# Decoder layer: recurrent-memory attention, masked cross-attention and a gated feed-forward

A Trainium2 kernel in raw Bass, and a series of changes to it. Each change is traced through the code, then its result is given.

The kernel computes one decoder layer over 16 time steps and 128 rows, with separate programs for SP, PE, ACT, Pool and DVE ordered by explicit semaphores. For each of four chunks of four heads, PE projects queries and keys into the two `pj` banks, ACT, DVE and Pool build positive features in a ring of three `KQ` slots, and PE forms Gram blocks in `pg` that are copied to `DG`, sent to DRAM and loaded back as `gh`. DVE solves a triangular system per chunk in `gm`, `yt` and `am`; SP sends `am` through DRAM into `mb`, PE applies it to the values and projects the result, and DVE adds that to `xn`. Cross-attention then runs step by step with scores in `pg`, transposed probabilities in `pa` and weighted values in `pj`, and a gated feed-forward closes the layer. Each use of a `pj` bank is numbered by `USE`, announced on `pj_full` and released on `pj_free`.

## The inputs

The reference program's inputs, by name, type and shape:

~~~text
x: float32 [16, 128, 128]
ctx_1024: float32 [16, 128, 128]
fside_BxSxS2_0: float32 [16, 128, 128]
mask_BxS2_ik0: int32 [16, 128]
L0_attn_w_qkvb: float32 [3088, 128]
L0_attn_w_o: float32 [128, 1024]
L0_attn_ln_g: float32 [128]
L0_attn_ln_b: float32 [128]
L0_xattn_WQ_w: float32 [128, 128]
L0_xattn_WQ_b: float32 [128]
L0_xattn_WK_w: float32 [128, 128]
L0_xattn_WK_b: float32 [128]
L0_xattn_WV_w: float32 [128, 128]
L0_xattn_WV_b: float32 [128]
L0_xattn_WO_w: float32 [128, 128]
L0_xattn_WO_b: float32 [128]
L0_ffn_w_gate: float32 [512, 128]
L0_ffn_w_up: float32 [512, 128]
L0_ffn_w_down: float32 [128, 512]
~~~

## The kernel

This version passes the check below. Parts that the changes do not touch are left out, as marked.

~~~python
from contextlib import ExitStack
import concourse.bass as bass
import numpy as np
from concourse import mybir
ALU = mybir.AluOpType
ACT = mybir.ActivationFunctionType
AX_X = mybir.AxisListType.X
F32 = mybir.dt.float32
BF16 = mybir.dt.bfloat16
I32 = mybir.dt.int32
P = 128
T = 16
NB = 128
D = 128
H = 16
DH = 64
HC = 4
NC = H // HC
NP = HC // 2
T1 = T + 1
B4 = 4
B8 = 8
NQ = NB // B4
QN = NQ // 4
NG = NB // B8
BT = B4 * T
KBW = B4 * 2 * T1
KQW = 2 * BT + KBW
RING = 3
RUN = HC * T1
PIECES = ((0, 3), (3, 3), (6, 2))
DK = D // H
DV = DK + 1
FF = 512
LN_EPS = 1e-5
MEM_EPS = 1e-5
MEM_SCALE = 1.0 / float(np.sqrt(DH))
NEG = -1.0e9
ROUND = 12582912.0
# ... lines 40 to 58 left out
def row_broadcast(dram, n):
    return bass.AP(tensor=dram.tensor, offset=0, ap=[[0, P], [1, n]])
def decoder_layer(nc, x, ctxT, fside, mask, maskT, wk, wq, wv, wbeta, wo, ln_g, ln_b,
                  xwq, xwk, xwv, xwo, xbq, xbk, xbv, xbo, wgate, wup, wdown, ident, sel, tri, out):
    USE = psum_uses()
    with ExitStack() as stack:
        def sb(name, shape, dt=F32):
            return stack.enter_context(nc.sbuf_tensor(name, shape, dt))
        def ps(name, shape):
            return stack.enter_context(nc.psum_tensor(name, shape, F32))
        def sem(name):
            return stack.enter_context(nc.semaphore(name))
        gram_dram = nc.dram_tensor("gram_scratch", (NC, 2, NB, T, RUN), F32, kind="Internal").ap()
        mem_dram = nc.dram_tensor("mem_scratch", (NC, NB, T, HC * T), F32, kind="Internal").ap()
# ... lines 73 to 100 left out
        KQ = ra_[:, 0:RING * QN * KQW].rearrange("p (u q w) -> p u q w", u=RING, q=QN)
        DG = ra_[:, RING * QN * KQW:].rearrange("p (u q b h s) -> p u q b h s", u=2, q=QN, b=B4, s=T1)
# ... lines 103 to 114 left out
        V = sb("V", [P, NG, HC * DH])
# ... lines 116 to 118 left out
        QP = [ot[:, 0, :, :], ot[:, 1, :, :]] + [
# ... lines 120 to 142 left out
        hq = rl[:, 0, :].bitcast(BF16).rearrange("p (a n) -> p a n", a=2)
        hT = rl[:, 1, :].bitcast(BF16).rearrange("p (a n) -> p a n", a=2)
        hqs = sb("hqs", [P, 2, 4])
        pj = ps("pj", [P, 2, 512])
        pg = ps("pg", [P, 4, 512])
        pa = ps("pa", [P, 2, 512])
        def bank(use):
            return pj[:, USE[use] % 2, :]
        x_in = [sem(f"x_in{g}") for g in range(4)]
        wqk_in = sem("wqk_in")
        w_in = sem("w_in")
        id_in = sem("id_in")
        c_in = sem("c_in")
        xw_in = sem("xw_in")
        ctx_in = sem("ctx_in")
        fw_in = sem("fw_in")
        bias_in = sem("bias_in")
        pj_full = sem("pj_full")
        pj_free = [sem("pj_free0"), sem("pj_free1")]
# ... lines 162 to 205 left out
        def keys_apart(e, slot, q):
            return (KQ[64 * e:64 * e + 64, slot, q, 2 * BT:KQW]
                    .rearrange("p q (b h s) -> p q b h s", b=B4, h=2)[:, :, :, e, :])
        def gram_copy(m, p, piece):
            q0, nq = PIECES[piece]
            g = 3 * (NP * m + p) + piece
            return (DG[:, m % 2, q0:q0 + nq, :, 2 * p:2 * p + 2, :].rearrange("p q b h s -> p (q b) (h s)"),
                    pg[:, g % 4, 0:nq * KBW].rearrange("p (r w) -> p r w", w=2 * T1))
        def drained(eng, use):
            eng.wait_ge(pj_free[USE[use] % 2], USE[use] // 2 + 1)
        def filled(eng, use):
            eng.wait_ge(pj_full, USE[use] + 1)
        block = stack.enter_context(nc.Block())
        @block.sync
        def _(sp):
            x_v = x.rearrange("t b d -> b t d")
            for g in range(4):
                sp.dma_start(xs[:, 4 * g:4 * g + 4, :], x_v[:, 4 * g:4 * g + 4, :]).then_inc(x_in[g], 16)
            sp.dma_start(id_s[:, :], ident).then_inc(id_in, 16)
            sp.dma_start(wb_s[:, :], wbeta).then_inc(wqk_in, 16)
            sp.dma_start(wqk_s[:, :, 0, :], wq).then_inc(wqk_in, 16)
            sp.dma_start(wqk_s[:, :, 1, :], wk).then_inc(wqk_in, 16)
            sp.dma_start(wv_s[:, :], wv).then_inc(w_in, 16)
            sp.dma_start(wo_s[:, :, :], wo).then_inc(w_in, 16)
            sp.dma_start(tri_s[:, :, :, :].rearrange("p a t s -> p (a t s)"),
                         row_broadcast(tri, 2 * T * T)).then_inc(c_in, 16)
            for n, r in enumerate((ln_g, ln_b, xbv, xbo)):
                sp.dma_start(rows[:, n, :], row_broadcast(r, D)).then_inc(c_in, 16)
            sp.dma_start(cols[:, 0:1], xbq).then_inc(c_in, 16)
            sp.dma_start(cols[:, 1:2], xbk).then_inc(c_in, 16)
            sp.dma_start(sel_s[:, :], sel).then_inc(c_in, 16)
            sp.dma_start(mcol_i[:, :], maskT).then_inc(c_in, 16)
            for w_s, w in ((xwq_s, xwq), (xwk_s, xwk), (xwv_s, xwv), (xwo_s, xwo)):
                sp.dma_start(w_s[:, :], w).then_inc(xw_in, 16)
            def send_matrices(c):
                sp.wait_ge(mt_ready, c + 1)
                sp.dma_start(mem_dram[c].rearrange("b s f -> b (s f)"),
                             am[:, :, :, :].rearrange("p s h t -> p (s h t)")).then_inc(mt_sent, 16)
                sp.wait_ge(mt_sent, 16 * (c + 1))
                if c >= 1:
                    sp.wait_ge(apply_full, 4 * NP * c)
                else:
                    sp.wait_ge(mb_zero, 1)
                for b in range(B8):
                    lo = T * b
                    sp.dma_start(mb[lo:lo + T, :, b, :],
                                 mem_dram[c].rearrange("(g b) s f -> b s g f", b=B8)[b]).then_inc(mb_in, 16)
            for c in range(NC):
                for n in range(4):
                    m = 4 * c + n
                    for e in range(2):
                        sp.wait_ge(gram_ev[e], 3 * (m + 1))
                    for a in range(2):
                        for b in range(B4):
                            lo = 64 * a + T * b
                            sp.dma_start(gram_dram[c, a].rearrange("(q b) t f -> b t q f", b=B4)[b, :, QN * n:QN * n + QN],
                                         DG[lo:lo + T, m % 2, :, b, :, :].rearrange("p q h s -> p q (h s)"),
                                         ).then_inc(dg_sent[m % 2], 16)
                    if c >= 1 and n == 2:
                        send_matrices(c - 1)
                for e in range(2):
                    sp.wait_ge(dg_sent[e], 256 * (c + 1))
                if c >= 1:
                    sp.wait_ge(mt_ready, c)
                for a in range(2):
                    sp.dma_start(gh[:, a, :, :, :].rearrange("p t h s -> p (t h s)"),
                                 gram_dram[c, a].rearrange("b t f -> b (t f)")).then_inc(gh_in, 16)
                if c == NC - 1:
                    filled(sp, ("qk", NC - 1, 3, NP - 1, 1))
                    sp.dma_start(ctx_s, ctxT).then_inc(ctx_in, 16)
                    sp.dma_start(bias_s, fside.rearrange("t q k -> q t k")).then_inc(bias_in, 16)
                    sp.dma_start(mrow.rearrange("p t k -> p (t k)").bitcast(I32),
                                 row_broadcast(mask, T * NB)).then_inc(bias_in, 16)
            send_matrices(NC - 1)
            sp.wait_ge(apply_full, 4 * NP * NC)
            sp.dma_start(wgu_f[:, 0, :], wgate).then_inc(fw_in, 16)
            sp.dma_start(wgu_f[:, 1, :], wup).then_inc(fw_in, 16)
            sp.dma_start(wd_f[:, :, :], wdown).then_inc(fw_in, 16)
            out_v = out.rearrange("t b d -> b t d")
            for g in range(4):
                for t in range(4 * g, 4 * g + 4):
                    drained(sp, ("down", t))
                sp.dma_start(out_v[:, 4 * g:4 * g + 4, :], xs[:, 4 * g:4 * g + 4, :]).then_inc(out_sent, 16)
            sp.wait_ge(out_sent, 64)
        @block.tensor
        def _(pe):
            def take(use):
                n = USE[use]
                if n >= 2:
                    pe.wait_ge(pj_free[n % 2], n // 2)
                return bank(use)
            def turn_rows(kind, round_, g, dt_bank=None):
                pe.wait_ge(xn_ready, 4 * round_ + g + 1)
                o = take((kind, g))
                for j in range(4):
                    mm = nc.tensor.transpose(o[:, 128 * j:128 * j + 128], xn[:, 4 * g + j, :], id_s[:, :])
                mm.then_inc(pj_full, 1)
            pe.wait_ge(id_in, 16)
            for g in range(4):
                turn_rows("xT", 0, g)
            for g in range(4):
                drained(pe, ("xT", g))
            pe.wait_ge(wqk_in, 48)
            o = take(("beta",))
            for t in range(T):
                mm = nc.tensor.matmul(o[:, H * t:H * t + H], xT[:, t::T], wb_s[:, :], start=True, stop=True)
            mm.then_inc(pj_full, 1)
            def project_qk(c, n, p):
                for a in range(2):
                    nc.tensor.matmul(take(("qk", c, n, p, a)), wqk_s[:, NP * c + p, a, :],
                                     xT[:, 512 * n:512 * n + 512], start=True, stop=True).then_inc(pj_full, 1)
            def grams(c, n, p):
                m = 4 * c + n
                u = NP * m + p
                pe.wait_ge(kq_ready, 2 * (u + 1))
                pe.wait_ge(kb_ready, 2 * (u + 1))
                kqu = KQ[:, u % RING]
                for k, (q0, nq) in enumerate(PIECES):
                    g = 3 * u + k
                    if g >= 4:
                        pe.wait_ge(gram_ev[g % 2], g // 2 - 1)
                    for j in range(nq):
                        mm = nc.tensor.matmul(pg[:, g % 4, KBW * j:KBW * j + KBW], kqu[:, q0 + j, 0:2 * BT],
                                              kqu[:, q0 + j, 2 * BT:KQW], start=True, stop=True)
                    mm.then_inc(gram_full, 1)
            def project_v(c):
                pe.wait_ge(w_in, 32)
                for n in range(8):
                    o = take(("v", c, n))
                    for j in range(2):
                        g = 2 * n + j
                        mm = nc.tensor.matmul(o[:, 256 * j:256 * j + 256], xT[:, 128 * g:128 * g + 128],
                                              wv_s[:, 256 * c:256 * c + 256], start=True, stop=True)
                    mm.then_inc(pj_full, 1)
            def apply_memory(c):
                pe.wait_ge(mb_in, 128 * (c + 1))
                for n in range(8):
                    drained(pe, ("v", c, n))
                for p in range(NP):
                    for r in range(4):
# ... lines 346 to 348 left out
                        for j in range(4):
                            for k in range(2):
                                h = 2 * p + k
                                mm = nc.tensor.matmul(
                                    pa[64 * k:64 * k + 64, i % 2, 128 * j:128 * j + 128],
                                    V[:, 4 * r + j, DH * h:DH * h + DH],
                                    mb[:, 4 * r + j, :, T * h:T * h + T], start=True, stop=True)
                        mm.then_inc(apply_full, 1)
            def project_out(c):
                pe.wait_ge(apply_ev, 4 * NP * (c + 1))
                for g in range(4):
                    o = take(("wo", c, g))
                    for j in range(4):
                        for p in range(NP):
                            mm = nc.tensor.matmul(o[:, 128 * j:128 * j + 128], ot[:, p, 4 * g + j, :],
                                                  wo_s[:, NP * c + p, :], start=(p == 0), stop=(p == NP - 1))
                    mm.then_inc(pj_full, 1)
            for c in range(NC + 1):
                if c < NC:
# ... lines 368 to 373 left out
                else:
                    pe.wait_ge(ctx_in, 16)
                    pe.wait_ge(xw_in, 64)
                    for n in range(4):
                        nc.tensor.matmul(take(("xk", n)), xwk_s[:, :], ctx_s[:, 512 * n:512 * n + 512],
                                         start=True, stop=True).then_inc(pj_full, 1)
                if c >= 1:
                    project_v(c - 1)
                    apply_memory(c - 1)
                    project_out(c - 1)
            for n in range(4):
                o = take(("xv", n))
                for j in range(4):
                    t = 4 * n + j
                    mm = nc.tensor.matmul(o[:, 128 * j:128 * j + 128], ctx_s[:, 128 * t:128 * t + 128],
                                          xwv_s[:, :], start=True, stop=True)
                mm.then_inc(pj_full, 1)
            for g in range(4):
                turn_rows("x1T", 1, g)
            for g in range(4):
                drained(pe, ("x1T", g))
                nc.tensor.matmul(take(("xq", g)), xwq_s[:, :], xT[:, 512 * g:512 * g + 512],
                                 start=True, stop=True).then_inc(pj_full, 1)
            for n in range(4):
                drained(pe, ("xk", n))
            for i in range(T + 2):
                def scores(j):
                    if i >= 1:
                        pe.wait_ge(t_exp, 4 * (i - 1) + j + 1)
                    nc.tensor.matmul(pg[:, j, :], QP[j][:, i, :], Kb[:, i, :, :],
                                     start=True, stop=True).then_inc(s_full, 1)
                def turn_probs(j):
                    n = 4 * (i - 1) + j
                    pe.wait_ge(p_norm, n + 1)
                    if n >= 2:
                        pe.wait_ge(pt_ev[j % 2], n // 2)
                    for h in range(4):
                        mm = nc.tensor.transpose(pa[:, j % 2, 128 * h:128 * h + 128],
                                                 tt[:, (i - 1) % 2, 4 * j + h, :], id_s[:, :])
                    mm.then_inc(pt_full, 1)
                def weigh_values(j):
                    t = i - 1
                    o = take(("pv", t)) if j == 0 else bank(("pv", t))
                    pe.wait_ge(pt_ev[j % 2], (4 * t + j) // 2 + 1)
                    for h in range(4 * j, 4 * j + 4):
                        mm = nc.tensor.matmul(o[:, 0:128], vp[:, t % 2, h, :], pt[:, j, 128 * (h % 4):128 * (h % 4) + 128],
                                              start=(h == 0), stop=(h == H - 1))
                    return mm
                here, before = i < T, 1 <= i <= T
                if here:
                    if i % 4 == 0:
                        for e in range(2):
                            pe.wait_ge(qp_ready[e], 2 * (i // 4 + 1))
                    scores(0)
                    scores(1)
                if i >= 2:
                    t = i - 2
                    o = take(("xo", t))
                    drained(pe, ("pv", t))
                    nc.tensor.matmul(o[:, 0:128], o2T[:, t % 2, :], xwo_s[:, :],
                                     start=True, stop=True).then_inc(pj_full, 1)
                if before:
                    turn_probs(0)
                    turn_probs(1)
                if here:
                    scores(2)
                    scores(3)
                if before:
                    pe.wait_ge(vp_ready, i)
                    weigh_values(0)
                    turn_probs(2)
                    weigh_values(1)
                    turn_probs(3)
                    weigh_values(2)
                    weigh_values(3).then_inc(pj_full, 1)
            pe.wait_ge(wsum_ready, 1)
            pe.wait_ge(ones_set, 2)
            nc.tensor.matmul(pg[:, 3, 0:3], ones[:, :], wsum[:, :], start=True, stop=True).then_inc(s_full, 1)
            pe.wait_ge(wq_ready, 1)
            for g in range(4):
                pe.wait_ge(fx_ready, g + 1)
                o = take(("x2T", g))[:, 0:256].bitcast(BF16)
                for j in range(4):
                    mm = nc.tensor.transpose(o[:, 128 * j:128 * j + 128], xqb[:, j, :], id_b[:, :])
                mm.then_inc(pj_full, 1)
            for i in range(T + 2):
                if i < T:
# ... lines 461 to 464 left out
                    for k in range(2):
                        mm = nc.tensor.matmul(pg[:, 2 * (i % 2) + k, :], xqT[:, i, :], wgu_b[:, k, :],
                                              start=True, stop=True)
                    mm.then_inc(gu_full, 1)
                if 1 <= i <= T:
                    t = i - 1
# ... lines 471 to 474 left out
                    for k in range(4):
                        mm = nc.tensor.transpose(o[:, 128 * k:128 * k + 128],
                                                 hq[:, t % 2, 128 * k:128 * k + 128], id_b[:, :])
                    mm.then_inc(hT_full, 1)
                if i >= 2:
                    t = i - 2
                    pe.wait_ge(hT_ready, t + 1)
                    o = take(("down", t))
                    for k in range(4):
                        mm = nc.tensor.matmul(o[:, 0:128], hT[:, t % 2, 128 * k:128 * k + 128], wd_b[:, k, :],
                                              start=(k == 0), stop=(k == 3))
                    mm.then_inc(pj_full, 1)
        @block.scalar
        def _(act):
            def freed(ins, use):
                ins.then_inc(pj_free[USE[use] % 2], 1)
# ... lines 491 to 498 left out
            def features(c, n, p):
                for a in range(2):
                    use = ("qk", c, n, p, a)
                    i = 2 * (NP * (4 * c + n) + p) + a
                    filled(act, use)
                    if i >= 2:
                        act.wait_ge(kq_ready, i - 1)
                    nc.scalar.activation(rl[:, i % 2, :], bank(use), ACT.Relu).then_inc(act_out, 1)
                    freed(nc.scalar.activation(ex[:, i % 2, :], bank(use), ACT.Exp), use)
            def copy_grams(c, n, p):
                m = 4 * c + n
                for k in range(3):
                    g = 3 * (NP * m + p) + k
                    if g % 2 == 0:
                        act.wait_ge(gram_full, g + 1)
                        if m >= 2:
                            act.wait_ge(dg_sent[m % 2], 128 * (m // 2))
                        nc.scalar.activation(*gram_copy(m, p, k), ACT.Copy).then_inc(gram_ev[0], 1)
            for c in range(NC + 1):
# ... lines 518 to 524 left out
                else:
                    act.wait_ge(selb_ready, 1)
                    for e in range(2):
                        act.wait_ge(dg_sent[e], 256 * NC)
                    for n in range(4):
                        filled(act, ("xk", n))
# ... lines 531 to 548 left out
            def place_queries(g):
                drained(act, ("xq", g))
                for j in range(2):
                    nc.scalar.activation(QP[j][:, 4 * g:4 * g + 4, :].rearrange("p t q -> p (t q)"), ex[:, g % 2, :],
                                         ACT.Copy, scale=sel_s[:, 4 + j:5 + j]).then_inc(qp_ready[0], 1)
            for g in range(4):
                place_queries(g)
            for i in range(T + 2):
                def exps(j):
                    act.wait_ge(s_max, 4 * i + j + 1)
                    if i >= 2:
                        act.wait_ge(pt_full, 4 * (i - 2) + j + 1)
                    for h in range(4 * j, 4 * j + 4):
                        last = nc.scalar.activation(
                            tt[:, i % 2, h, :], pg[:, j, 128 * (h % 4):128 * (h % 4) + 128], ACT.Exp,
                            bias=mx[:, i % 2, h:h + 1], scale=-1.0, accum_out=rs[:, i % 2, h:h + 1])
                    last.then_inc(t_exp, 1)
                def copy_probs(j):
                    t = i - 1
                    act.wait_ge(pt_full, 4 * t + j + 1)
                    if t >= 1:
                        filled(act, ("pv", t - 1))
                    nc.scalar.activation(pt[:, j, :], pa[:, 0, :], ACT.Copy).then_inc(pt_ev[0], 1)
                here, before = i < T, 1 <= i <= T
                if here:
# ... lines 574 to 608 left out
        def _(pool):
            norms = [0]
            def inverse_std(groups):
                for g in groups:
                    norms[0] += 1
                    pool.wait_ge(var_ready, norms[0])
                    r = rstd[:, 4 * g:4 * g + 4]
                    nc.gpsimd.tensor_scalar(r, mv[:, 4 * g:4 * g + 4, 1], LN_EPS, 1.0,
                                            ALU.add, ALU.mult).then_inc(var_eps, 1)
                    pool.wait_ge(var_eps, norms[0])
                    nc.gpsimd.tensor_tensor(r, r, half[:, :], ALU.pow).then_inc(rstd_ready, 1)
            nc.gpsimd.memset(ones[:, :], 1.0).then_inc(ones_set, 1)
            nc.gpsimd.memset(half[:, :], -0.5).then_inc(ones_set, 1)
            pool.wait_ge(ones_set, 2)
            inverse_std(range(4))
            pool.wait_ge(c_in, 144)
            for g in range(4):
                pool.wait_ge(xn_ready, g + 1)
                v = xs[:, 4 * g:4 * g + 4, :]
                nc.gpsimd.tensor_tensor(v, v, rows[:, 1, :].unsqueeze(1).broadcast_to([P, 4, D]),
                                        ALU.add).then_inc(xs_biased, 1)
            nc.gpsimd.memset(KQ[:, :, :, 2 * BT:KQW], 0.0).then_inc(pool_step, 1)
            pool.wait_ge(pool_step, 1)
            for e in range(2):
                for slot in range(RING):
                    nc.gpsimd.memset(keys_apart(e, slot, slice(0, QN))[:, :, :, T:T1], 1.0).then_inc(pool_step, 1)
            pool.wait_ge(pool_step, 1 + 2 * RING)
            for m in range(4 * NC):
                for p in range(NP):
                    u = NP * m + p
                    pool.wait_ge(kq_ready, 2 * (u + 1))
                    for e in range(2):
                        nc.gpsimd.tensor_scalar(
                            keys_apart(e, u % RING, slice(0, QN))[:, :, :, 0:T],
                            KQ[64 * e:64 * e + 64, u % RING, :, BT:2 * BT].rearrange("p q (b t) -> p q b t", b=B4),
                            1.0, 1.0, ALU.mult, ALU.mult).then_inc(kb_ready, 1)
                    if u == 2:
                        pool.wait_ge(kb_ready, 2 * (u + 1))
                        nc.gpsimd.memset(mb[:, :, :, :], 0.0).then_inc(mb_zero, 1)
                        pool.wait_ge(mb_zero, 1)
            pool.wait_ge(kb_ready, 2 * NP * 4 * NC)
            pool.wait_ge(mask_ready, 1)
            pool.wait_ge(bias_in, 32)
            steps = 1 + 2 * RING
            for ins in ((pen, mrow, mcol[:, :].unsqueeze(2).broadcast_to([P, T, P]), ALU.mult),
                        (bias_s, bias_s, pen, ALU.mult)):
                nc.gpsimd.tensor_tensor(ins[0], ins[1], ins[2], ins[3]).then_inc(pool_step, 1)
                steps += 1
                pool.wait_ge(pool_step, steps)
            nc.gpsimd.tensor_scalar(pen, pen, -1.0, -NEG, ALU.add, ALU.mult).then_inc(pool_step, 1)
            pool.wait_ge(pool_step, steps + 1)
            nc.gpsimd.tensor_tensor(bias_s, bias_s, pen, ALU.add).then_inc(bias_ready, 1)
            for g in range(5):
# ... lines 662 to 665 left out
                if g == 0:
                    pool.wait_ge(apply_full, 4 * NP * NC)
                    nc.gpsimd.memset(vp, 0.0).then_inc(vp_zero, 1)
            for g in range(4):
                pool.wait_ge(xn_ready, 4 + g + 1)
                v = xs[:, 4 * g:4 * g + 4, :]
                nc.gpsimd.tensor_tensor(v, v, rows[:, 3, :].unsqueeze(1).broadcast_to([P, 4, D]),
                                        ALU.add).then_inc(xs_biased, 1)
            for t in range(T):
                for j in range(4):
                    pool.wait_ge(rden_ready, 4 * t + j + 1)
                    v = tt[:, t % 2, 4 * j:4 * j + 4, :]
                    nc.gpsimd.tensor_tensor(
                        v, v, rden[:, t % 2, 4 * j:4 * j + 4].unsqueeze(2).broadcast_to([P, 4, P]),
                        ALU.mult).then_inc(p_norm, 1)
            inverse_std(range(4))
        @block.vector
        def _(dve):
            count = [0]
            norms = [0]
            def link(ins):
                count[0] += 1
                ins.then_inc(dve_step, 1)
                dve.wait_ge(dve_step, count[0])
            def row_stats(src, g):
                for t in range(4 * g, 4 * g + 4):
                    last = nc.vector.bn_stats(stats[:, t, :], src[:, t, :])
                link(last)
                for t in range(4 * g, 4 * g + 4):
                    last = nc.vector.bn_aggr(mv[:, t, :], stats[:, t, :])
                last.then_inc(var_ready, 1)
                norms[0] += 1
                return norms[0]
            def normalise(dst, src, g, norm):
                dve.wait_ge(rstd_ready, norm)
                for t in range(4 * g, 4 * g + 4):
                    last = nc.vector.tensor_scalar(dst[:, t, :], src[:, t, :], mv[:, t, 0:1], rstd[:, t:t + 1],
                                                   ALU.subtract, ALU.mult)
                return last
# ... lines 705 to 718 left out
            def positive_features(c, n, p):
                u = NP * (4 * c + n) + p
                if u >= RING:
                    dve.wait_ge(gram_full, 3 * (u - RING + 1))
                for a in range(2):
                    i = 2 * u + a
                    dve.wait_ge(act_out, i + 1)
                    drained(dve, ("qk", c, n, p, a))
                    nc.vector.scalar_tensor_tensor(
                        out=KQ[:, u % RING, :, BT * a:BT * a + BT],
                        in0=ex[:, i % 2, :].rearrange("p (q w) -> p q w", w=BT), scalar=1.0,
                        in1=rl[:, i % 2, :].rearrange("p (q w) -> p q w", w=BT),
                        op0=ALU.min, op1=ALU.add).then_inc(kq_ready, 1)
            def copy_grams(c, n, p):
                m = 4 * c + n
                for k in range(3):
                    g = 3 * (NP * m + p) + k
                    if g % 2 == 1:
                        dve.wait_ge(gram_full, g + 1)
                        if m >= 2:
                            dve.wait_ge(dg_sent[m % 2], 128 * (m // 2))
                        nc.vector.tensor_copy(*gram_copy(m, p, k)).then_inc(gram_ev[1], 1)
            ra, kd, den, u, r1, wm, rho, gam = (small[:, k, :, :] for k in range(8))
            full = [P, T, HC, T]
            def over_t(v):
                return v.rearrange("p s h -> p h s").unsqueeze(1).broadcast_to(full)
            def solve_start(c):
                dve.wait_ge(gh_in, 32 * (c + 1))
                if c >= 1:
                    dve.wait_ge(mt_sent, 16 * c)
                Hh, G = gh[:, 0, :, :, 0:T], gh[:, 1, :, :, 0:T]
                qsum, ksum = gh[:, 0, :, :, T], gh[:, 1, :, :, T]
                be = beta[:, :, HC * c:HC * c + HC]
                sht = "p s h t -> p t h s"
                def tri_of(k):
                    return tri_s[:, k, :, :].unsqueeze(2).broadcast_to(full)
                link(nc.vector.reciprocal(ra, ksum))
                link(nc.vector.tensor_tensor(am[:, :, :, :], tri_of(0), over_t(ra), ALU.mult))
                link(nc.vector.tensor_tensor(gm[:, :, :, :], G, am[:, :, :, :], ALU.mult))
                link(nc.vector.tensor_tensor(am[:, :, :, :], tri_of(1), over_t(ra), ALU.mult))
                link(nc.vector.tensor_tensor(yt[:, :, :, :].rearrange(sht), Hh, am[:, :, :, :], ALU.mult))
                nc.vector.tensor_reduce(kd, gm[:, :, :, :], AX_X, ALU.add)
                link(nc.vector.tensor_reduce(gam, yt[:, :, :, :].rearrange(sht), AX_X, ALU.add))
                if c >= 1:
                    add_projected(c - 1, 0)
                    add_projected(c - 1, 1)
                link(nc.vector.tensor_tensor(kd, kd, ra, ALU.mult))
                link(nc.vector.memset(kd[:, 0, :], 1.0))
                link(nc.vector.tensor_scalar(den, kd, MEM_EPS, None, ALU.add))
                nc.vector.reciprocal(u, den)
                link(nc.vector.scalar_tensor_tensor(out=gam, in0=qsum, scalar=MEM_EPS, in1=gam,
                                                    op0=ALU.mult, op1=ALU.add))
                link(nc.vector.reciprocal(gam, gam))
                nc.vector.tensor_scalar(gam, gam, MEM_SCALE, None, ALU.mult)
                link(nc.vector.tensor_tensor(r1, be, kd, ALU.mult))
                link(nc.vector.tensor_tensor(wm, r1, u, ALU.mult))
                link(nc.vector.tensor_tensor(rho, wm, u, ALU.mult))
                link(nc.vector.tensor_tensor(rho, rho, ra, ALU.mult))
                link(nc.vector.tensor_tensor(gm[:, :, :, :], gm[:, :, :, :],
                                             rho.unsqueeze(3).broadcast_to(full), ALU.mult))
            def solve_columns(hi, lo):
                for s in range(hi, lo - 1, -1):
                    w = T - s
                    pr = tmp[:, 0:s * HC * w].rearrange("p (r h t) -> p r h t", r=s, h=HC)
                    link(nc.vector.tensor_tensor(
                        pr, yt[:, s, :, s:T].unsqueeze(1).broadcast_to([P, s, HC, w]),
                        gm[:, s, :, 0:s].rearrange("p h r -> p r h").unsqueeze(3).broadcast_to([P, s, HC, w]),
                        ALU.mult))
                    link(nc.vector.tensor_tensor(yt[:, 0:s, :, s:T], yt[:, 0:s, :, s:T], pr, ALU.subtract))
            def solve_end(c):
                link(nc.vector.tensor_tensor(yt[:, :, :, :], yt[:, :, :, :],
                                             wm.unsqueeze(3).broadcast_to(full), ALU.mult))
                nc.vector.tensor_tensor(am[:, :, :, :], yt[:, :, :, :], over_t(gam), ALU.mult).then_inc(mt_ready, 1)
            def copy_values(c):
                for n in range(8):
                    use = ("v", c, n)
                    filled(dve, use)
                    nc.vector.tensor_copy(V[:, 2 * n:2 * n + 2, :].rearrange("p a b -> p (a b)"),
                                          bank(use)).then_inc(pj_free[USE[use] % 2], 1)
            def add_projected(c, g):
                use = ("wo", c, g)
                filled(dve, use)
                v = xn[:, 4 * g:4 * g + 4, :].rearrange("p t d -> p (t d)")
                nc.vector.tensor_tensor(v, bank(use), v, ALU.add).then_inc(pj_free[USE[use] % 2], 1)
            for c in range(NC):
                units = [(n, p) for n in range(4) for p in range(NP)]
                positive_features(c, *units[0])
                for k, unit in enumerate(units):
                    if k + 1 < len(units):
                        positive_features(c, *units[k + 1])
                    copy_grams(c, *unit)
                    if c >= 1 and 1 <= k <= 5:
                        solve_columns(T - 1 - 3 * (k - 1), T - 3 - 3 * (k - 1))
                    if c >= 1 and k == 5:
                        solve_end(c - 1)
                if c >= 1:
                    copy_values(c - 1)
                solve_start(c)
                if c >= 1:
                    add_projected(c - 1, 2)
                    add_projected(c - 1, 3)
            solve_columns(T - 1, 1)
            solve_end(NC - 1)
            dve.wait_ge(bias_in, 32)
            nc.vector.tensor_scalar(mrow, mrow.bitcast(I32), 0.0, None, ALU.not_equal).then_inc(mask_ready, 1)
            copy_values(NC - 1)
            def attention_stats(g):
                drained(dve, ("wo", NC - 1, g))
                attn_norm[g] = row_stats(xn, g)
            def add_attention(g):
                dve.wait_ge(rstd_ready, attn_norm[g])
                for t in range(4 * g, 4 * g + 4):
                    last = nc.vector.scalar_tensor_tensor(out=xn[:, t, :], in0=xn[:, t, :], scalar=mv[:, t, 0:1],
                                                          in1=rows[:, 0, :], op0=ALU.subtract, op1=ALU.mult)
                link(last)
                for t in range(4 * g, 4 * g + 4):
                    last = nc.vector.scalar_tensor_tensor(out=xs[:, t, :], in0=xn[:, t, :], scalar=rstd[:, t:t + 1],
                                                          in1=xs[:, t, :], op0=ALU.mult, op1=ALU.add)
                link(last)
                x1_norm[g] = row_stats(xs, g)
            def rows_ready(g):
                normalise(xn, xs, g, x1_norm[g]).then_inc(xn_ready, 1)
            def add_value_bias(n):
                use = ("xv", n)
                filled(dve, use)
                nc.vector.tensor_tensor(
                    vx[:, 4 * n:4 * n + 4, :], bank(use).rearrange("p (t f) -> p t f", f=D),
                    rows[:, 2, :].unsqueeze(1).broadcast_to([P, 4, D]),
                    ALU.add).then_inc(pj_free[USE[use] % 2], 1)
# ... lines 848 to 870 left out
            for g in range(4):
                use = ("xq", g)
                filled(dve, use)
                if g >= 2:
                    for e in range(2):
                        dve.wait_ge(qp_ready[e], 2 * (g - 1))
                nc.vector.scalar_tensor_tensor(
                    out=ex[:, g % 2, :], in0=bank(use), scalar=cols[:, 0:1],
# ... lines 879 to 881 left out
                for j in (2, 3):
                    last = nc.vector.tensor_scalar(
                        QP[j][:, 4 * g:4 * g + 4, :].rearrange("p t q -> p (t q)"), ex[:, g % 2, :],
                        sel_s[:, 4 + j:5 + j], None, ALU.mult)
                    last.then_inc(qp_ready[1], 1)
            dve.wait_ge(bias_ready, 1)
            dve.wait_ge(vp_zero, 1)
            drained(dve, ("xv", 3))
            dve.wait_ge(xs_biased, 8)
            for i in range(T + 2):
                def largest(j):
                    dve.wait_ge(s_full, 4 * i + j + 1)
                    for h in range(4):
                        hh = 4 * j + h
                        s = pg[:, j, 128 * h:128 * h + 128]
                        last = nc.vector.tensor_tensor_reduce(s, s, bias_s[:, i, :], -1.0, 3.0e38,
                                                              ALU.add, ALU.min, mx[:, i % 2, hh:hh + 1])
                    last.then_inc(s_max, 1)
                def invert_sums(j):
                    dve.wait_ge(t_exp, 4 * i + j + 1)
                    r = slice(4 * j, 4 * j + 4)
                    nc.vector.reciprocal(rden[:, i % 2, r], rs[:, i % 2, r]).then_inc(rden_ready, 1)
                def copy_probs(j):
                    t = i - 1
                    dve.wait_ge(pt_full, 4 * t + j + 1)
                    if t >= 1:
                        filled(dve, ("pv", t - 1))
                    nc.vector.tensor_copy(pt[:, j, :], pa[:, 1, :]).then_inc(pt_ev[1], 1)
                here, before = i < T, 1 <= i <= T
                if here:
# ... lines 912 to 997 left out
def kernel(**inputs):
# ... lines 999 to 1002 left out
    def pairs(m):
        return m.reshape(H // 2, 2 * DH, D).transpose(2, 0, 1)
# ... lines 1005 to 1039 left out
    for name, v in host.items():
        v = np.ascontiguousarray(v)
        arrays[f"in_{name}"] = v
        args.append(nc.dram_tensor(f"in_{name}", v.shape, mybir.dt.from_np(v.dtype), kind="ExternalInput").ap())
    args.append(nc.dram_tensor("out_0", (T, NB, D), F32, kind="ExternalOutput").ap())
# ... lines 1045 to 1048 left out
~~~

## The check

Each version is built for the chip and then run in the instruction-level simulator with its race detector on. The run must end, and the outputs must be finite and agree with the reference within bounds. A version can fail by a data race (a PSUM bank conflict among them), a semaphore race, a deadlock, NaN or inf, wrong values, a read of memory that it has not written, or a refusal by the build. The simulator fills memory that was never written with NaN and refuses most reads of bytes that still belong to an earlier tile.

## Change 1, to the kernel above

~~~diff
--- before.py
+++ after.py
@@ -788,6 +788,8 @@
             def solve_end(c):
                 link(nc.vector.tensor_tensor(yt[:, :, :, :], yt[:, :, :, :],
                                              wm.unsqueeze(3).broadcast_to(full), ALU.mult))
+                if c >= 1:
+                    dve.wait_ge(mt_sent, 16 * c)
                 nc.vector.tensor_tensor(am[:, :, :, :], yt[:, :, :, :], over_t(gam), ALU.mult).then_inc(mt_ready, 1)
             def copy_values(c):
                 for n in range(8):
@@ -807,18 +809,24 @@
                     if k + 1 < len(units):
                         positive_features(c, *units[k + 1])
                     copy_grams(c, *unit)
-                    if c >= 1 and 1 <= k <= 5:
-                        solve_columns(T - 1 - 3 * (k - 1), T - 3 - 3 * (k - 1))
-                    if c >= 1 and k == 5:
-                        solve_end(c - 1)
+                    if c == 1:
+                        if k == 1:
+                            solve_start(0)
+                        if 2 <= k <= 4:
+                            solve_columns(T - 1 - 5 * (k - 2), T - 5 - 5 * (k - 2))
+                        if k == 4:
+                            solve_end(0)
                 if c >= 1:
                     copy_values(c - 1)
-                solve_start(c)
-                if c >= 1:
+                    solve_start(c)
+                    solve_columns(T - 1, 6)
+                    add_projected(c - 1, 0)
+                    solve_columns(5, 3)
+                    add_projected(c - 1, 1)
+                    solve_columns(2, 1)
                     add_projected(c - 1, 2)
+                    solve_end(c)
                     add_projected(c - 1, 3)
-            solve_columns(T - 1, 1)
-            solve_end(NC - 1)
             dve.wait_ge(bias_in, 32)
             nc.vector.tensor_scalar(mrow, mrow.bitcast(I32), 0.0, None, ALU.not_equal).then_inc(mask_ready, 1)
             copy_values(NC - 1)
~~~

The change runs `solve_start(0)` through `solve_end(0)` inside iteration 1, solves every later chunk at the end of its own iteration between the `add_projected` calls, and adds an `mt_sent` wait to `solve_end`. Two things are to be checked: whether the `mt_ready` counts awaited in `send_matrices` and before the `gh` loads are always reachable, and whether `am` is rewritten only after its previous matrices are sent.

`mt_ready` rises once per `solve_end`. `solve_end(0)` runs at `k == 4` of DVE's iteration 1, on `gh` loads that SP issued in its iteration 0, and `solve_end(c)` for c of 1 to 3 runs inside iteration c. SP asks for count c in its iteration c and for 4 after the loop, so every count is reachable. For c of 1 to 3, `solve_start(c)` writes `am` only after `dve.wait_ge(mt_sent, 16 * c)`, the full send of chunk c - 1.

`solve_start` still calls `add_projected(c - 1, 0)` and `add_projected(c - 1, 1)`, and the loop now calls both again. Let `("wo", 0, 0)` have number u. Its first reading brings `pj_free[u % 2]` to u // 2 + 1, which is what `take(("wo", 0, 2))`, number u + 2, awaits, so PE writes that bank. The second reading waits for `pj_full` at u + 1, long met; DVE has waited for u + 2 at most, while PE's new write is announced by u + 3. Nothing orders the two accesses, and the Trainium skill's page "PSUM — Partial Sum Buffer" forbids two engines in one bank and quadrant at once. The doubled addition into `xn` is a second fault, visible only in final values.

Verdict: it fails with a data race.

Result: the version failed with a data race.

~~~text
PsumBankConflict: PSUM bank conflict (core 0): DVE READ(pj) and the earlier PE WRITE(pj) both use PSUM bank 1, partitions 0-31, and nothing orders them: the earlier instruction is PE instruction #296 and engine DVE is only synchronized with PE instructions through #288. Two engines may not access one 2048-byte PSUM bank within the same 32-partition quadrant at the same time, reads included and whether or not their bytes overlap (here partitions 0-127 on PE and 0-127 on DVE): the bank is one single-ported RAM per partition and the hardware does not arbitrate. On trn2 the NEFF runs to completion and NRT reports TRAINIUM_NC_ERROR_TYPE_PSUM_COLLISION (NRT_EXEC_COMPLETED_WITH_ERR, code 1004), a colliding read can return corrupted data and a colliding Activation or DVE write is mostly dropped; measured for every pairing of a PE write, an Activation read or write and a DVE read or write in one block, clean across quadrants and across banks. Order the two with a semaphore wait, or put them on different banks. (neuron-cc's scheduler fences such pairs, in a pass concourse does not run; Tile serializes the accesses to each PSUM bank.)
[cut]
~~~

## Change 2, to the kernel above

~~~diff
--- before.py
+++ after.py
@@ -149,7 +149,6 @@
         def bank(use):
             return pj[:, USE[use] % 2, :]
         x_in = [sem(f"x_in{g}") for g in range(4)]
-        wqk_in = sem("wqk_in")
         w_in = sem("w_in")
         id_in = sem("id_in")
         c_in = sem("c_in")
@@ -222,9 +221,9 @@
             for g in range(4):
                 sp.dma_start(xs[:, 4 * g:4 * g + 4, :], x_v[:, 4 * g:4 * g + 4, :]).then_inc(x_in[g], 16)
             sp.dma_start(id_s[:, :], ident).then_inc(id_in, 16)
-            sp.dma_start(wb_s[:, :], wbeta).then_inc(wqk_in, 16)
-            sp.dma_start(wqk_s[:, :, 0, :], wq).then_inc(wqk_in, 16)
-            sp.dma_start(wqk_s[:, :, 1, :], wk).then_inc(wqk_in, 16)
+            sp.dma_start(wb_s[:, :], wbeta).then_inc(w_in, 16)
+            sp.dma_start(wqk_s[:, :, 0, :], wq).then_inc(w_in, 16)
+            sp.dma_start(wqk_s[:, :, 1, :], wk).then_inc(w_in, 16)
             sp.dma_start(wv_s[:, :], wv).then_inc(w_in, 16)
             sp.dma_start(wo_s[:, :, :], wo).then_inc(w_in, 16)
             sp.dma_start(tri_s[:, :, :, :].rearrange("p a t s -> p (a t s)"),
@@ -261,8 +260,8 @@
                             sp.dma_start(gram_dram[c, a].rearrange("(q b) t f -> b t q f", b=B4)[b, :, QN * n:QN * n + QN],
                                          DG[lo:lo + T, m % 2, :, b, :, :].rearrange("p q h s -> p q (h s)"),
                                          ).then_inc(dg_sent[m % 2], 16)
-                    if c >= 1 and n == 2:
-                        send_matrices(c - 1)
+                    if c == 1 and n == 2:
+                        send_matrices(0)
                 for e in range(2):
                     sp.wait_ge(dg_sent[e], 256 * (c + 1))
                 if c >= 1:
@@ -276,7 +275,8 @@
                     sp.dma_start(bias_s, fside.rearrange("t q k -> q t k")).then_inc(bias_in, 16)
                     sp.dma_start(mrow.rearrange("p t k -> p (t k)").bitcast(I32),
                                  row_broadcast(mask, T * NB)).then_inc(bias_in, 16)
-            send_matrices(NC - 1)
+                if c >= 1:
+                    send_matrices(c)
             sp.wait_ge(apply_full, 4 * NP * NC)
             sp.dma_start(wgu_f[:, 0, :], wgate).then_inc(fw_in, 16)
             sp.dma_start(wgu_f[:, 1, :], wup).then_inc(fw_in, 16)
@@ -305,7 +305,7 @@
                 turn_rows("xT", 0, g)
             for g in range(4):
                 drained(pe, ("xT", g))
-            pe.wait_ge(wqk_in, 48)
+            pe.wait_ge(w_in, 80)
             o = take(("beta",))
             for t in range(T):
                 mm = nc.tensor.matmul(o[:, H * t:H * t + H], xT[:, t::T], wb_s[:, :], start=True, stop=True)
@@ -329,7 +329,6 @@
                                               kqu[:, q0 + j, 2 * BT:KQW], start=True, stop=True)
                     mm.then_inc(gram_full, 1)
             def project_v(c):
-                pe.wait_ge(w_in, 32)
                 for n in range(8):
                     o = take(("v", c, n))
                     for j in range(2):
@@ -744,8 +743,6 @@
                 return v.rearrange("p s h -> p h s").unsqueeze(1).broadcast_to(full)
             def solve_start(c):
                 dve.wait_ge(gh_in, 32 * (c + 1))
-                if c >= 1:
-                    dve.wait_ge(mt_sent, 16 * c)
                 Hh, G = gh[:, 0, :, :, 0:T], gh[:, 1, :, :, 0:T]
                 qsum, ksum = gh[:, 0, :, :, T], gh[:, 1, :, :, T]
                 be = beta[:, :, HC * c:HC * c + HC]
@@ -759,9 +756,6 @@
                 link(nc.vector.tensor_tensor(yt[:, :, :, :].rearrange(sht), Hh, am[:, :, :, :], ALU.mult))
                 nc.vector.tensor_reduce(kd, gm[:, :, :, :], AX_X, ALU.add)
                 link(nc.vector.tensor_reduce(gam, yt[:, :, :, :].rearrange(sht), AX_X, ALU.add))
-                if c >= 1:
-                    add_projected(c - 1, 0)
-                    add_projected(c - 1, 1)
                 link(nc.vector.tensor_tensor(kd, kd, ra, ALU.mult))
                 link(nc.vector.memset(kd[:, 0, :], 1.0))
                 link(nc.vector.tensor_scalar(den, kd, MEM_EPS, None, ALU.add))
@@ -788,6 +782,8 @@
             def solve_end(c):
                 link(nc.vector.tensor_tensor(yt[:, :, :, :], yt[:, :, :, :],
                                              wm.unsqueeze(3).broadcast_to(full), ALU.mult))
+                if c >= 1:
+                    dve.wait_ge(mt_sent, 16 * c)
                 nc.vector.tensor_tensor(am[:, :, :, :], yt[:, :, :, :], over_t(gam), ALU.mult).then_inc(mt_ready, 1)
             def copy_values(c):
                 for n in range(8):
@@ -807,18 +803,24 @@
                     if k + 1 < len(units):
                         positive_features(c, *units[k + 1])
                     copy_grams(c, *unit)
-                    if c >= 1 and 1 <= k <= 5:
-                        solve_columns(T - 1 - 3 * (k - 1), T - 3 - 3 * (k - 1))
-                    if c >= 1 and k == 5:
-                        solve_end(c - 1)
+                    if c == 1:
+                        if k == 1:
+                            solve_start(0)
+                        if 2 <= k <= 4:
+                            solve_columns(T - 1 - 5 * (k - 2), T - 5 - 5 * (k - 2))
+                        if k == 4:
+                            solve_end(0)
                 if c >= 1:
                     copy_values(c - 1)
-                solve_start(c)
-                if c >= 1:
+                    solve_start(c)
+                    solve_columns(T - 1, 6)
+                    add_projected(c - 1, 0)
+                    solve_columns(5, 3)
+                    add_projected(c - 1, 1)
+                    solve_columns(2, 1)
                     add_projected(c - 1, 2)
+                    solve_end(c)
                     add_projected(c - 1, 3)
-            solve_columns(T - 1, 1)
-            solve_end(NC - 1)
             dve.wait_ge(bias_in, 32)
             nc.vector.tensor_scalar(mrow, mrow.bitcast(I32), 0.0, None, ALU.not_equal).then_inc(mask_ready, 1)
             copy_values(NC - 1)
~~~

The change merges `wqk_in` into `w_in`, solves and sends each chunk from the second on within its own iteration, and moves the `mt_sent` wait from `solve_start` to `solve_end`. Two things are to be checked: whether `gh_in` alone keeps `solve_start(c)` from writing `am` before `send_matrices(c - 1)` has read it, and whether every wait in `send_matrices(c)` can be met at its new place.

Each chunk has two `gh` loads of 16 counts, so `gh_in` at `32 * (c + 1)` needs both loads of chunk c. SP issues them after `send_matrices(c - 1)`, which stands after n of 2 in iteration 1 for c of 1, and at the end of iteration c - 1 for c of 2 and 3. Inside that call SP waits for `mt_sent` at 16 * c, so `am` has been read before the loads are issued, and `solve_start(c)` writes it only after they land.

`send_matrices(0)` needs `mt_ready` 1, raised at `k == 4`; the Gram copies before that need `dg_sent` only for `m` up to 4, already issued. `send_matrices(c)` needs c + 1. `solve_end(c)` follows `solve_start(c)`, fed by the loads just issued, and three `add_projected` calls, whose projections need `mb_in` at 128 * c, issued by `send_matrices(c - 1)`. The same `apply_memory(c - 1)` brings `apply_full` to 8 * c. Each `add_projected` group of chunks 0 to 2 is called once. `w_in` collects five loads, 80 counts, awaited before the first projection, so `wv_s` and `wo_s` are covered.

Verdict: it passes the check.

Result: the version passed the check.

## Change 3, on top of change 2

~~~diff
--- before.py
+++ after.py
@@ -329,6 +329,7 @@
                                               kqu[:, q0 + j, 2 * BT:KQW], start=True, stop=True)
                     mm.then_inc(gram_full, 1)
             def project_v(c):
+                pe.wait_ge(w_in, 32)
                 for n in range(8):
                     o = take(("v", c, n))
                     for j in range(2):
@@ -396,49 +397,42 @@
             for n in range(4):
                 drained(pe, ("xk", n))
             for i in range(T + 2):
-                def scores(j):
-                    if i >= 1:
-                        pe.wait_ge(t_exp, 4 * (i - 1) + j + 1)
-                    nc.tensor.matmul(pg[:, j, :], QP[j][:, i, :], Kb[:, i, :, :],
-                                     start=True, stop=True).then_inc(s_full, 1)
-                def turn_probs(j):
-                    n = 4 * (i - 1) + j
-                    pe.wait_ge(p_norm, n + 1)
-                    if n >= 2:
-                        pe.wait_ge(pt_ev[j % 2], n // 2)
-                    for h in range(4):
-                        mm = nc.tensor.transpose(pa[:, j % 2, 128 * h:128 * h + 128],
-                                                 tt[:, (i - 1) % 2, 4 * j + h, :], id_s[:, :])
-                    mm.then_inc(pt_full, 1)
-                def weigh_values(j):
-                    t = i - 1
-                    o = take(("pv", t)) if j == 0 else bank(("pv", t))
-                    pe.wait_ge(pt_ev[j % 2], (4 * t + j) // 2 + 1)
-                    for h in range(4 * j, 4 * j + 4):
-                        mm = nc.tensor.matmul(o[:, 0:128], vp[:, t % 2, h, :], pt[:, j, 128 * (h % 4):128 * (h % 4) + 128],
-                                              start=(h == 0), stop=(h == H - 1))
-                    return mm
-                here, before = i < T, 1 <= i <= T
-                if here:
-                    if i % 4 == 0:
-                        for e in range(2):
-                            pe.wait_ge(qp_ready[e], 2 * (i // 4 + 1))
-                    scores(0)
-                    scores(1)
+                if i < T:
+                    for e in range(2):
+                        pe.wait_ge(qp_ready[e], 2 * (i // 4 + 1))
+                    for j in range(4):
+                        if i >= 1:
+                            pe.wait_ge(t_exp, 4 * (i - 1) + j + 1)
+                        nc.tensor.matmul(pg[:, j, :], QP[j][:, i, :], Kb[:, i, :, :],
+                                         start=True, stop=True).then_inc(s_full, 1)
                 if i >= 2:
                     t = i - 2
                     o = take(("xo", t))
                     drained(pe, ("pv", t))
                     nc.tensor.matmul(o[:, 0:128], o2T[:, t % 2, :], xwo_s[:, :],
                                      start=True, stop=True).then_inc(pj_full, 1)
-                if before:
+                if 1 <= i <= T:
+                    t = i - 1
+                    def turn_probs(j):
+                        n = 4 * t + j
+                        pe.wait_ge(p_norm, n + 1)
+                        if n >= 2:
+                            pe.wait_ge(pt_ev[j % 2], n // 2)
+                        for h in range(4):
+                            mm = nc.tensor.transpose(pa[:, j % 2, 128 * h:128 * h + 128],
+                                                     tt[:, t % 2, 4 * j + h, :], id_s[:, :])
+                        mm.then_inc(pt_full, 1)
+                    def weigh_values(j):
+                        pe.wait_ge(pt_ev[j % 2], (4 * t + j) // 2 + 1)
+                        for h in range(4):
+                            hh = 4 * j + h
+                            mm = nc.tensor.matmul(pv[:, 0:128], vp[:, t % 2, hh, :], pt[:, j, 128 * h:128 * h + 128],
+                                                  start=(hh == 0), stop=(hh == H - 1))
+                        return mm
                     turn_probs(0)
                     turn_probs(1)
-                if here:
-                    scores(2)
-                    scores(3)
-                if before:
-                    pe.wait_ge(vp_ready, i)
+                    pv = take(("pv", t))
+                    pe.wait_ge(vp_ready, t + 1)
                     weigh_values(0)
                     turn_probs(2)
                     weigh_values(1)
~~~

The change issues all four score matmuls at the head of each attention iteration, takes the `pv` bank after `turn_probs(1)`, and adds a `w_in` wait to `project_v`. Two things are to be checked: whether the `t_exp` counts for `j` of 2 and 3 are reachable before that iteration's `turn_probs` calls, and whether `xo` and `pv` banks are still taken in the order of `USE`.

PE's iteration i now waits for `t_exp` at 4 * (i - 1) + j + 1, for j of 0 to 3, before its first transpose. `exps(j)` of ACT's iteration i - 1 raises it, after `s_max` at the same count and `pt_full` at 4 * (i - 3) + j + 1. `largest(j)` raises `s_max` from an `s_full` count that the four score matmuls of PE's iteration i - 1 supply, and the transposes of step i - 3 stand in PE's iteration i - 2. `copy_probs` in iteration i - 1 waits for transposes of step i - 2, which PE issues in its iteration i - 1. None of these waits needs PE's iteration i, so all four counts arrive. They also keep a score matmul off `pg[:, j, :]` until `exps(j)` of the step before has read it.

Iterations 2 to T take `("xo", i - 2)` and then `("pv", i - 1)`. In the version it starts from, `weigh_values(0)` took `pv` behind `xo` too, so the order of `USE` stands. `t = i - 1` is set after `t = i - 2`, and `pv` before any weighing. The added wait asks for 32 where PE has already seen 80.

Verdict: it passes the check.

Result: the version passed the check.

## Change 4, on top of change 3

~~~diff
--- before.py
+++ after.py
@@ -329,7 +329,6 @@
                                               kqu[:, q0 + j, 2 * BT:KQW], start=True, stop=True)
                     mm.then_inc(gram_full, 1)
             def project_v(c):
-                pe.wait_ge(w_in, 32)
                 for n in range(8):
                     o = take(("v", c, n))
                     for j in range(2):
@@ -638,7 +637,6 @@
                     if u == 2:
                         pool.wait_ge(kb_ready, 2 * (u + 1))
                         nc.gpsimd.memset(mb[:, :, :, :], 0.0).then_inc(mb_zero, 1)
-                        pool.wait_ge(mb_zero, 1)
             pool.wait_ge(kb_ready, 2 * NP * 4 * NC)
             pool.wait_ge(mask_ready, 1)
             pool.wait_ge(bias_in, 32)
~~~

The change removes the `w_in` wait at the head of `project_v` and Pool's own wait on `mb_zero` after the memset of `mb`. Two things are to be checked: whether the zeros in `mb` have landed before any other access to those bytes, and whether the earlier wait for `w_in` at 80 covers the loads of `wv_s` and `wo_s`.

The memset raises `mb_zero` on completion. SP passes `sp.wait_ge(mb_zero, 1)` in `send_matrices(0)` before it loads `mb`, and PE reads `mb` after `mb_in` at 128, so those bytes are ordered. `w_in` counts five loads of 16, and `pe.wait_ge(w_in, 80)` needs all five, `wv_s` and `wo_s` included.

The next instructions on Pool's queue are the two key copies of u = 3. Their wait, `kq_ready` at 8, comes from DVE, whose `gram_full` waits up to there cover nothing later than Pool's copies of u = 1. Nothing holds them behind the memset. The Trainium skill's "GPSIMD Engine Reference" states that each Q7 core serves its 16-partition share of every instruction and starts the next once that share is done. The simulator counts shares from the instruction's first partition: the 128-partition memset gives partitions 64 to 79 to core 4, while the copy with e = 1, starting at partition 64, gives them to core 0. Core 0 can finish its zeros and reach that copy while core 4 still writes zeros. Two cores then write the same 16 partitions at once, a hazard even though `mb` and `KQ` hold different bytes.

Verdict: it fails with a data race.

Result: the version failed with a data race.

~~~text
RaceCondition: Serialization hazard (Pool instruction with Q7 core 4 writing SBUF partitions 64-79 then Pool instruction with Q7 core 0 writing SBUF partitions 64-79): the earlier instruction is Pool instruction #33 and engine Pool is only synchronized with Pool instructions through #32 when the current instruction issues; two Q7 cores both reading, or both writing, the same 16 SBUF partitions at the same time can corrupt data and hang the Pool engine (seen on trn2 hardware). Make the Pool engine wait for the earlier instruction's completion before it issues the current one.
Earlier instruction:
I-3939 :  PL Memset wait:S[kb_ready]>=6 out=[dt.float32@mb_set:[[8192, 128], [1, 8192]]] mode=Const constant=0  update:S[mb_zero]++1
Current instruction:
[cut]
~~~

## Change 5, on top of change 3

~~~diff
--- before.py
+++ after.py
@@ -149,6 +149,7 @@
         def bank(use):
             return pj[:, USE[use] % 2, :]
         x_in = [sem(f"x_in{g}") for g in range(4)]
+        wqk_in = sem("wqk_in")
         w_in = sem("w_in")
         id_in = sem("id_in")
         c_in = sem("c_in")
@@ -221,9 +222,9 @@
             for g in range(4):
                 sp.dma_start(xs[:, 4 * g:4 * g + 4, :], x_v[:, 4 * g:4 * g + 4, :]).then_inc(x_in[g], 16)
             sp.dma_start(id_s[:, :], ident).then_inc(id_in, 16)
-            sp.dma_start(wb_s[:, :], wbeta).then_inc(w_in, 16)
-            sp.dma_start(wqk_s[:, :, 0, :], wq).then_inc(w_in, 16)
-            sp.dma_start(wqk_s[:, :, 1, :], wk).then_inc(w_in, 16)
+            sp.dma_start(wb_s[:, :], wbeta).then_inc(wqk_in, 16)
+            sp.dma_start(wqk_s[:, :, 0, :], wq).then_inc(wqk_in, 16)
+            sp.dma_start(wqk_s[:, :, 1, :], wk).then_inc(wqk_in, 16)
             sp.dma_start(wv_s[:, :], wv).then_inc(w_in, 16)
             sp.dma_start(wo_s[:, :, :], wo).then_inc(w_in, 16)
             sp.dma_start(tri_s[:, :, :, :].rearrange("p a t s -> p (a t s)"),
@@ -260,8 +261,8 @@
                             sp.dma_start(gram_dram[c, a].rearrange("(q b) t f -> b t q f", b=B4)[b, :, QN * n:QN * n + QN],
                                          DG[lo:lo + T, m % 2, :, b, :, :].rearrange("p q h s -> p q (h s)"),
                                          ).then_inc(dg_sent[m % 2], 16)
-                    if c == 1 and n == 2:
-                        send_matrices(0)
+                    if c >= 1 and n == 2:
+                        send_matrices(c - 1)
                 for e in range(2):
                     sp.wait_ge(dg_sent[e], 256 * (c + 1))
                 if c >= 1:
@@ -275,8 +276,7 @@
                     sp.dma_start(bias_s, fside.rearrange("t q k -> q t k")).then_inc(bias_in, 16)
                     sp.dma_start(mrow.rearrange("p t k -> p (t k)").bitcast(I32),
                                  row_broadcast(mask, T * NB)).then_inc(bias_in, 16)
-                if c >= 1:
-                    send_matrices(c)
+            send_matrices(NC - 1)
             sp.wait_ge(apply_full, 4 * NP * NC)
             sp.dma_start(wgu_f[:, 0, :], wgate).then_inc(fw_in, 16)
             sp.dma_start(wgu_f[:, 1, :], wup).then_inc(fw_in, 16)
@@ -305,7 +305,7 @@
                 turn_rows("xT", 0, g)
             for g in range(4):
                 drained(pe, ("xT", g))
-            pe.wait_ge(w_in, 80)
+            pe.wait_ge(wqk_in, 48)
             o = take(("beta",))
             for t in range(T):
                 mm = nc.tensor.matmul(o[:, H * t:H * t + H], xT[:, t::T], wb_s[:, :], start=True, stop=True)
@@ -737,6 +737,8 @@
                 return v.rearrange("p s h -> p h s").unsqueeze(1).broadcast_to(full)
             def solve_start(c):
                 dve.wait_ge(gh_in, 32 * (c + 1))
+                if c >= 1:
+                    dve.wait_ge(mt_sent, 16 * c)
                 Hh, G = gh[:, 0, :, :, 0:T], gh[:, 1, :, :, 0:T]
                 qsum, ksum = gh[:, 0, :, :, T], gh[:, 1, :, :, T]
                 be = beta[:, :, HC * c:HC * c + HC]
@@ -750,6 +752,9 @@
                 link(nc.vector.tensor_tensor(yt[:, :, :, :].rearrange(sht), Hh, am[:, :, :, :], ALU.mult))
                 nc.vector.tensor_reduce(kd, gm[:, :, :, :], AX_X, ALU.add)
                 link(nc.vector.tensor_reduce(gam, yt[:, :, :, :].rearrange(sht), AX_X, ALU.add))
+                if c >= 1:
+                    add_projected(c - 1, 0)
+                    add_projected(c - 1, 1)
                 link(nc.vector.tensor_tensor(kd, kd, ra, ALU.mult))
                 link(nc.vector.memset(kd[:, 0, :], 1.0))
                 link(nc.vector.tensor_scalar(den, kd, MEM_EPS, None, ALU.add))
@@ -776,8 +781,6 @@
             def solve_end(c):
                 link(nc.vector.tensor_tensor(yt[:, :, :, :], yt[:, :, :, :],
                                              wm.unsqueeze(3).broadcast_to(full), ALU.mult))
-                if c >= 1:
-                    dve.wait_ge(mt_sent, 16 * c)
                 nc.vector.tensor_tensor(am[:, :, :, :], yt[:, :, :, :], over_t(gam), ALU.mult).then_inc(mt_ready, 1)
             def copy_values(c):
                 for n in range(8):
@@ -797,24 +800,18 @@
                     if k + 1 < len(units):
                         positive_features(c, *units[k + 1])
                     copy_grams(c, *unit)
-                    if c == 1:
-                        if k == 1:
-                            solve_start(0)
-                        if 2 <= k <= 4:
-                            solve_columns(T - 1 - 5 * (k - 2), T - 5 - 5 * (k - 2))
-                        if k == 4:
-                            solve_end(0)
+                    if c >= 1 and 1 <= k <= 5:
+                        solve_columns(T - 1 - 3 * (k - 1), T - 3 - 3 * (k - 1))
+                    if c >= 1 and k == 5:
+                        solve_end(c - 1)
                 if c >= 1:
                     copy_values(c - 1)
-                    solve_start(c)
-                    solve_columns(T - 1, 6)
-                    add_projected(c - 1, 0)
-                    solve_columns(5, 3)
-                    add_projected(c - 1, 1)
-                    solve_columns(2, 1)
+                solve_start(c)
+                if c >= 1:
                     add_projected(c - 1, 2)
-                    solve_end(c)
                     add_projected(c - 1, 3)
+            solve_columns(T - 1, 1)
+            solve_end(NC - 1)
             dve.wait_ge(bias_in, 32)
             nc.vector.tensor_scalar(mrow, mrow.bitcast(I32), 0.0, None, ALU.not_equal).then_inc(mask_ready, 1)
             copy_values(NC - 1)
~~~

The change restores `wqk_in`, the solve spread over the next chunk's units, the later `send_matrices` calls and the `mt_sent` wait in `solve_start`, keeping the new attention order. Two things are to be checked: whether `solve_end(c - 1)` can raise `mt_ready` without needing anything SP sends after `send_matrices(c - 1)`, and whether the wait in `solve_start` protects `am` through the following `solve_end`.

In DVE's iteration c, `solve_end(c - 1)` comes at k of 5, after Gram copies for `m` up to 4 * c + 2. The copies of that last `m` wait for `dg_sent[0]` at 128 * (2 * c + 1), which SP's sends at n of 0 complete; the other `m` need only the previous iteration. `solve_start(c - 1)` needed `gh_in` at 32 * c and `mt_sent` at 16 * (c - 1), both from SP's iteration c - 1 or earlier. The five column calls cover 15 to 13, 12 to 10, 9 to 7, 6 to 4 and 3 to 1. So `mt_ready` reaches c with nothing that SP issues after `send_matrices(c - 1)`, which stands after n of 2.

`solve_start(c)` waits for `mt_sent` at 16 * c, the complete reads of `am` for chunks 0 to c - 1. SP's next read of `am` is in `send_matrices(c)`, behind `mt_ready` at c + 1, which only the last write in `solve_end(c)` raises. No reader falls between the two writers. Each `add_projected` group of chunks 0 to 2 is again called once, two in `solve_start` and two after it. `wqk_in` totals 48 and `w_in` 32, the counts that PE awaits.

Verdict: it passes the check.

Result: the version passed the check.

## Change 6, to the kernel above

~~~diff
--- before.py
+++ after.py
@@ -432,14 +432,28 @@
                     drained(pe, ("pv", t))
                     nc.tensor.matmul(o[:, 0:128], o2T[:, t % 2, :], xwo_s[:, :],
                                      start=True, stop=True).then_inc(pj_full, 1)
-                if before:
+                if 1 <= i <= T:
+                    t = i - 1
+                    def turn_probs(j):
+                        n = 4 * t + j
+                        pe.wait_ge(p_norm, n + 1)
+                        if n >= 2:
+                            pe.wait_ge(pt_ev[j % 2], n // 2)
+                        for h in range(4):
+                            mm = nc.tensor.transpose(pa[:, j % 2, 128 * h:128 * h + 128],
+                                                     tt[:, t % 2, 4 * j + h, :], id_s[:, :])
+                        mm.then_inc(pt_full, 1)
+                    def weigh_values(j):
+                        pe.wait_ge(pt_ev[j % 2], (4 * t + j) // 2 + 1)
+                        for h in range(4):
+                            hh = 4 * j + h
+                            mm = nc.tensor.matmul(pv[:, 0:128], vp[:, t % 2, hh, :], pt[:, j, 128 * h:128 * h + 128],
+                                                  start=(hh == 0), stop=(hh == H - 1))
+                        return mm
                     turn_probs(0)
                     turn_probs(1)
-                if here:
-                    scores(2)
-                    scores(3)
-                if before:
-                    pe.wait_ge(vp_ready, i)
+                    pv = take(("pv", t))
+                    pe.wait_ge(vp_ready, t + 1)
                     weigh_values(0)
                     turn_probs(2)
                     weigh_values(1)
~~~

The change redefines `turn_probs` and `weigh_values` inside the attention iteration, takes the `pv` bank after `turn_probs(1)`, and drops the block that calls `scores(2)` and `scores(3)`. Two things are to be checked: whether `pv` and `t` hold this iteration's values whenever the redefined functions run, and whether `s_full` reaches the `4 * i + j + 1` awaited in `largest(j)` for every `j`.

Where an iteration issues `xo`, `t = i - 2` is set first; `t = i - 1` is then set before the two functions are redefined, and `pv = take(("pv", t))` precedes the first `weigh_values`. The calls all follow in the same iteration, so both names hold this iteration's values.

PE now issues only `scores(0)` and `scores(1)`, so `s_full` rises by two per iteration. After iteration 0 it is 2, which serves `largest(0)` and `largest(1)`. `largest(2)` of iteration 0 awaits 3. `exps(0)` raises `t_exp` to 1, PE's iteration 1 issues `scores(0)` again into `pg[:, 0, :]`, and that supplies the 3. DVE then reads `pg[:, 2, :]`, which no score matmul has written. Its earlier writers are the Gram matmuls, at most three blocks of `KBW` = 136 columns, so columns 0 to 407. For h of 3 the read covers columns 384 to 511, and 408 to 511 were never written. A second fault lies behind it: attention supplies 32 counts of `s_full` against 64 awaited, but this read comes in iteration 0.

Verdict: it reads memory that it has not written, or goes out of bounds.

Result: the version read memory that it had not written, or went out of bounds.

~~~text
RuntimeError: Attempt to read data for psum tensor pg (id: 2) accessed memory that's partially uninitialized
~~~
